# A change to a kernel

A Trainium2 kernel in Tile. Each change is traced through the code before it is run; then its result is given, and at the end why.

## The inputs

From the reference program:

~~~python
kernel_name = 'mk_recurrent_d1_jaxref_r8_95ae8a'
_drawn_inputs = setup_inputs
def setup_inputs(seed: int=0):
    np.random.seed(seed)
    _w = jnp.asarray
    def _L0_attn_setup():
        import jax, jax.numpy as jnp
        import numpy as np
        D_MODEL, N_HEADS, LATENT, ROPE = (512, 128, 64, 64)
        HEAD_DIM = D_MODEL // N_HEADS
        B, S = (2, 128)
        key = jax.random.key(seed)
        ks = jax.random.split(key, 9)
        def w(k, i, o):
            return jax.random.normal(k, (i, o), dtype=jnp.float32) * (1.0 / np.sqrt(i))
        return {'x': jax.random.normal(ks[0], (B, S, D_MODEL), dtype=jnp.float32), 'Wq_down': w(ks[1], D_MODEL, LATENT), 'Wq_up': w(ks[2], LATENT, N_HEADS * HEAD_DIM), 'Wq_rope': w(ks[3], D_MODEL, N_HEADS * ROPE), 'Wkv_down': w(ks[4], D_MODEL, LATENT), 'Wk_up': w(ks[5], LATENT, N_HEADS * HEAD_DIM), 'Wv_up': w(ks[6], LATENT, N_HEADS * HEAD_DIM), 'Wk_rope': w(ks[7], D_MODEL, ROPE), 'Wo': w(ks[8], N_HEADS * HEAD_DIM, D_MODEL)}
    _L0_attn_in = _L0_attn_setup()
    def _L0_ffn_setup():
        import jax, jax.numpy as jnp
        import numpy as np
        LORA_SCALING = 1.0 / 2.0
        def _qlora_linear(x, wq, A, B):
            w = jnp.tile(wq, (1, 4))
            base = x @ w.T
            lora = x @ A.T @ B.T
            return base + lora * LORA_SCALING
        key = jax.random.key(seed)
        ks = jax.random.split(key, 10)
        d, h, r = (512, 1376, 2)
        return {'x': jax.random.normal(ks[0], (16, 1, d), dtype=jnp.float32), 'w1q': jax.random.normal(ks[1], (h, d // 4), dtype=jnp.float32) * 0.02, 'a1': jax.random.normal(ks[2], (r, d), dtype=jnp.float32) * 0.02, 'b1': jax.random.normal(ks[3], (h, r), dtype=jnp.float32) * 0.02, 'w3q': jax.random.normal(ks[4], (h, d // 4), dtype=jnp.float32) * 0.02, 'a3': jax.random.normal(ks[5], (r, d), dtype=jnp.float32) * 0.02, 'b3': jax.random.normal(ks[6], (h, r), dtype=jnp.float32) * 0.02, 'w2q': jax.random.normal(ks[7], (d, h // 4), dtype=jnp.float32) * 0.02, 'a2': jax.random.normal(ks[8], (r, h), dtype=jnp.float32) * 0.02, 'b2': jax.random.normal(ks[9], (d, r), dtype=jnp.float32) * 0.02}
    _L0_ffn_in = _L0_ffn_setup()
    _d = {'L0_attn_x': _L0_attn_in['x'], 'L0_attn_Wq_down': _L0_attn_in['Wq_down'], 'L0_attn_Wq_up': _L0_attn_in['Wq_up'], 'L0_attn_Wq_rope': _L0_attn_in['Wq_rope'], 'L0_attn_Wkv_down': _L0_attn_in['Wkv_down'], 'L0_attn_Wk_up': _L0_attn_in['Wk_up'], 'L0_attn_Wv_up': _L0_attn_in['Wv_up'], 'L0_attn_Wk_rope': _L0_attn_in['Wk_rope'], 'L0_attn_Wo': _L0_attn_in['Wo'], 'L0_ffn_w1q': _L0_ffn_in['w1q'], 'L0_ffn_a1': _L0_ffn_in['a1'], 'L0_ffn_b1': _L0_ffn_in['b1'], 'L0_ffn_w3q': _L0_ffn_in['w3q'], 'L0_ffn_a3': _L0_ffn_in['a3'], 'L0_ffn_b3': _L0_ffn_in['b3'], 'L0_ffn_w2q': _L0_ffn_in['w2q'], 'L0_ffn_a2': _L0_ffn_in['a2'], 'L0_ffn_b2': _L0_ffn_in['b2']}
    _x0 = _d['L0_attn_x']
    _d['L0_attn_x'] = jax.random.normal(jax.random.fold_in(jax.random.key(seed), 1), (8, 256, 512), dtype=_x0.dtype)
    del _x0
    return _d
def setup_inputs(seed=0):
    import zlib
    import numpy as np
    out = dict(_drawn_inputs(seed))
    spreads = {}
    factors = {}
    for name, (base, spread) in spreads.items():
        noise = np.random.default_rng([zlib.crc32(name.encode()), seed]).standard_normal(out[name].shape)
        drawn = base * np.exp(spread * noise) if base else spread * noise
        out[name] = jnp.asarray(drawn.astype(out[name].dtype))
    for name, factor in factors.items():
        out[name] = (out[name] * factor).astype(out[name].dtype)
    return out
~~~

## The kernel

This version passes the check below. Parts that the changes do not touch are left out, as marked.

~~~python
from contextlib import ExitStack
import concourse.bass as bass
import concourse.tile as tile
from concourse import mybir
from concourse.bass import ds
from concourse.masks import make_identity
from concourse._compat import with_exitstack
F32 = mybir.dt.float32
I32 = mybir.dt.int32
AF = mybir.ActivationFunctionType
ALU = mybir.AluOpType
AX = mybir.AxisListType
PSUM = bass.MemoryType.PSUM
P = 128
B, S, D = 8, 256, 512
NT = B * S
KT = D // P
H, HD, R, LAT = 128, 4, 64, 64
NG, NI = 8, 8
TB = 512
NTB = NT // TB
F = 1376
FQ = F // 4
CH = [(0, 128), (128, 128), (256, 88)]
NCH = 11
EPS = 1e-5
QSCALE = float((HD + R) ** -0.5)
@with_exitstack
def mla_ffn_gate_kernel(
# ... lines 30 to 38 left out
    kmask: bass.AP,
    w1t: bass.AP,
    w3t: bass.AP,
    a13: bass.AP,
    b13: bass.AP,
    w2t: bass.AP,
    a2: bass.AP,
    b2: bass.AP,
    out: bass.AP,
):
    nc = tc.nc
    ctx.enter_context(tc.manual_schedule())
    def pool(name, bufs, stack=ctx, **kw):
        return stack.enter_context(tc.tile_pool(name=name, bufs=bufs, **kw))
    const = pool("const", 1)
    ident = const.tile([P, P], F32, name="ident")
    make_identity(nc, ident)
    wup_sb = const.tile([P, 4, P], F32, name="wup_sb")
    wv_sb = const.tile([P, 4, P], F32, name="wv_sb")
    mask_sb = const.tile([P, 8], F32, name="mask_sb")
    sides_sb = const.tile([P, 2], F32, name="sides_sb")
    vpads = [const.tile([P, 8, 4, 32], F32, name=f"vpad{n}") for n in range(2)]
    dram = pool("dram", 1, space=bass.MemoryType.DRAM)
    xs_d = [dram.tile([P, 7, 2, S], F32, name=f"xs_d{n}") for n in range(NTB)]
    cs_d = [dram.tile([P, TB], F32, name=f"cs_d{n}") for n in range(NTB)]
    krs_d = [dram.tile([R, TB], F32, name=f"kr_d{n}") for n in range(NTB)]
    sums_d = [dram.tile([P, 4, 2, P], F32, name=f"sums_d{n}") for n in range(32)]
    gates_d = [dram.tile([P, D], F32, name=f"gate_d{n}") for n in range(NT // P)]
    actp = pool("act", 4)
    wp = pool("wrope", 2)
    qcp = pool("qc", 2)
    qrp = pool("qr", 4)
    vp = pool("v", 2)
    wsp = pool("wsum", 2)
    xsp = pool("xsum", 1)
    qtp = pool("qt", 1)
    ps_all = pool("ps", 8, space=PSUM)
    def bank(name):
        return ps_all.tile([P, 512], F32, tag="b", name=name)
# ... lines 78 to 81 left out
    def load_act(b):
        if b < B:
            acts[b] = actp.tile([P, 3, S], F32, tag="act", name=f"act_{b}")
            cols = ds(b % 2 * S, S)
            nc.sync.dma_start(out=acts[b][:, 0, :], in_=cs_d[b // 2][:, cols])
            kr = krs_d[b // 2].rearrange("(a i) s -> i a s", a=2)[:, :, cols]
            for r in range(4):
                nc.sync.dma_start(out=acts[b][32 * r : 32 * r + 32, 1:3, :], in_=kr)
    def load_rope(j):
        if j < units:
            t = wp.tile([P, KT, 4 * R], F32, tag="w", name=f"w_{j}")
            sg, u = j // 4 % 8, j % 4
            nc.sync.dma_start(out=t, in_=w_rope[sg, u // 2][:, :, ds(u % 2 * 4 * R, 4 * R)])
            ropes[j] = t
    def sum_w(j):
        if j < units:
            t = wsp.tile([P, 4, 2, P], F32, tag="ws", name=f"ws_{j}")
            if j < 32:
# ... lines 100 to 103 left out
                nc.gpsimd.tensor_sub(t[:, 3], q(0, 1), t[:, 1])
                nc.sync.dma_start(out=sums_d[j], in_=t)
            else:
                nc.sync.dma_start(out=t, in_=sums_d[j % 32])
            wsums[j] = t
    def sum_x(p, xnT):
        q = lambda k, e: xnT[:, 2 * k : 2 * k + 2, ds(e * S, S)]
        for i, of in ((0, q(0, 0)), (1, q(1, 0)), (2, q(1, 1))):
            nc.sync.dma_start(out=xs_d[p][:, i], in_=of)
        t = {i: xsp.tile([P, 2, S], F32, tag=f"x{i}", name=f"xt{i}_{p}") for i in range(3, 7)}
        for i, one, two in (
            (3, q(0, 1), q(0, 0)),
            (4, q(1, 1), t[3]),
            (5, q(1, 1), q(0, 1)),
            (6, q(1, 0), t[4]),
        ):
            nc.gpsimd.tensor_sub(t[i], one, two)
            nc.sync.dma_start(out=xs_d[p][:, i], in_=t[i])
    def load_xs(p):
        if p < B // 2:
            xsums[p] = {}
            for i in (0, 4, 5, 3, 1, 6, 2):
                xsums[p][i] = xsp.tile([P, 2, S], F32, tag=f"x{i}", name=f"x{i}_{p}")
                nc.sync.dma_start(out=xsums[p][i], in_=xs_d[p][:, i])
    def on_columns(to, w, x, start, stop):
        for t in range(4):
            tile_ = slice(32 * t, 32 * t + 32)
            nc.tensor.matmul(to[tile_], w[:, tile_], x, start=start, stop=stop, skip_group_check=True)
    def product(bank_, w, x, first):
        for c in range(2):
            on_columns(bank_, w[:, c], x[:, c], first and c == 0, c == 1)
    class Project:
        def __init__(self, j):
            self.j = j
            self.n, self.u = 2 * (j // 4), j % 4
            w, self.s = ropes[j], wsums[j]
            self.a = lambda a, k: w[:, 2 * k : 2 * k + 2, a::2]
            self.x = xsums[j // 32]
            if self.u == 0:
                for n in (self.n, self.n + 1):
                    qrs[n] = qrp.tile([P, 2, 8, 4, 32], F32, tag="qr", name=f"qr_{n}")
            self.banks = []
            self.e = [qtp.tile([P, S], F32, tag=f"e{i}", name=f"e{i}_{j}") for i in range(4)]
        def out(self, a, e):
            return qrs[self.n + e][:, a, :, self.u, :]
        def split(self, t):
            return t.rearrange("p (q i) -> p q i", i=32)
        def first(self):
            for i, (w, x) in enumerate(
                ((self.a(0, 0), 0), (self.s[:, 1], 4), (self.s[:, 2], 5), (self.s[:, 0], 3))
            ):
                self.banks.append(bank(f"q{i}_{self.j}")[:, 0:S])
                product(self.banks[i], w, self.x[x], True)
        def take(self, i):
            nc.scalar.copy(self.e[i], self.banks[i])
        def join(self):
            m1, m6, m7, m5 = self.e
            nc.gpsimd.tensor_add(m6, m6, m1)
            nc.gpsimd.tensor_add(m7, m7, m6)
            nc.gpsimd.tensor_add(self.out(1, 1), self.split(m7), self.split(m5))
        def second(self):
            for i, w, x in ((0, self.a(0, 1), 1), (2, self.a(1, 1), 6), (3, self.s[:, 3], 2)):
                product(self.banks[i], w, self.x[x], False)
            nc.scalar.copy(self.out(0, 0), self.split(self.banks[0]))
        def end(self):
            nc.vector.tensor_add(self.out(1, 0), self.split(self.e[1]), self.split(self.banks[2]))
            nc.vector.tensor_add(self.out(0, 1), self.split(self.e[1]), self.split(self.banks[3]))
        def all(self):
            self.first()
            for i in (0, 2, 3, 1):
                self.take(i)
            self.join()
            self.second()
            self.end()
    class Prepare:
        def __init__(self, p, g):
            self.p, self.g = p, g
            self.qk = [bank(f"q{'qk'[k]}_{p}_{g}") for k in range(2)]
            for t in range(4):
                to = slice(32 * t, 32 * t + 32)
                for e in range(2):
                    for k in range(2):
                        rows = slice(64 * k, 64 * k + 64)
                        nc.tensor.matmul(
                            self.qk[k][to, ds(e * S, S)],
                            wup_sb[rows, g, to],
                            acts[2 * p + e][rows, 0, :],
                            start=True,
                            stop=True,
                        )
        def take(self):
            qc = qcp.tile([P, 2, S], F32, tag="qc", name=f"qc_{self.p}_{self.g}")
            nc.scalar.copy(qc.rearrange("p e s -> p (e s)"), self.qk[0])
            kc = qcp.tile([P, 2, S], F32, tag="kc", name=f"kc_{self.p}_{self.g}")
            nc.scalar.mul(kc.rearrange("p e s -> p (e s)"), self.qk[1], QSCALE)
            for e in range(2):
                qks[2 * self.p + e, self.g] = qc[:, e], kc[:, e]
    def spread(n):
        b, sg = blocks[n]
        qcm = qcp.tile([P, 8, 4, 32], F32, tag="qcm", name=f"qcm_{n}")
        nc.gpsimd.tensor_mul(
            qcm,
            qks[b, sg // 2][0].rearrange("p (q i) -> p q i", i=32).unsqueeze(2).to_broadcast([P, 8, 4, 32]),
            mask_sb[:, ds(4 * (sg % 2), 4)].unsqueeze(1).unsqueeze(3).to_broadcast([P, 8, 4, 32]),
        )
        qcms[n] = qcm
    def values(b):
        vall = vp.tile([P, 8, 8, 4, HD], F32, tag="vall", name=f"vall_{b}")
        flat = vall.rearrange("p k s r d -> p (k s r d)")
        for half in range(2):
            ps = bank(f"vps_{b}_{half}")
            for k in range(4):
                for t in range(4):
                    nc.tensor.matmul(
                        ps[32 * t : 32 * t + 32, ds(k * P, P)],
                        acts[b][:, 0, ds((4 * half + k) * 32, 32)],
                        wv_sb[:, t, :],
                        start=True,
                        stop=True,
                    )
            nc.scalar.copy(flat[:, ds(half * 512, 512)], ps)
        valls[b] = vall
    def place_values(n):
        b, sg = blocks[n]
        vpad = vpads[sg % 2]
        for t in range(4):
            rows = slice(32 * t, 32 * t + 32)
            nc.gpsimd.tensor_copy(vpad[rows, :, :, 8 * t + 4 * (sg % 2) :][..., :4], valls[b][rows, :, sg])
        vpad_of[n] = vpad
    def first_phase(between):
        st = ExitStack()
        fw = pool("fw", 1, st)
        wdn_sb = fw.tile([P, KT, P], F32, name="wdn_sb")
        ck_sb = fw.tile([P, KT, P], F32, name="ck_sb")
        cks_sb = fw.tile([P, 1], F32, name="cks_sb")
        w1_sb = fw.tile([P, NCH, P], F32, name="w1_sb")
        w3_sb = fw.tile([P, NCH, P], F32, name="w3_sb")
        b13_sb = fw.tile([98, NCH, P], F32, name="b13_sb")
        w2_sb = fw.tile([P, 3, D], F32, name="w2_sb")
        a2_sb = fw.tile([P, 4, 3, 32], F32, name="a2_sb")
        f1 = pool("f1", 1, st)
        f2 = pool("f2", 2, st)
        xts, xns, xnT, xsum, mids = {}, {}, {}, {}, {}
        def load_x(tb):
            xts[tb] = []
            for n in range(4):
                t = f1.tile([P, D], F32, tag="xt", name=f"xt_{tb}_{n}", bufs=6)
                nc.sync.dma_start(out=t, in_=x[ds(tb * TB + n * P, P), :])
                xts[tb].append(t)
        def load_chunks(to, of):
            of = of.rearrange("p (q f) -> p q f", q=4)
            nc.sync.dma_start(
                out=to[:, 0:8].rearrange("p (q n) m -> p q (n m)", q=4), in_=of[:, :, 0:256]
            )
            nc.sync.dma_start(out=to[:, 8:11, 0:88], in_=of[:, 0:3, 256:344])
            nc.sync.dma_start(
                out=to[:, 8:10, 96:128],
                in_=of[:, 3, 256:320].rearrange("p (m i) -> p m i", m=2),
            )
            nc.sync.dma_start(out=to[:, 10, 96:120], in_=of[:, 3, 320:344])
        for t in (w1_sb, w3_sb, b13_sb):
            nc.gpsimd.memset(t[:, 8:11, 88:96], 0.0)
            nc.gpsimd.memset(t[:, 10, 120:128], 0.0)
        load_x(0)
        with tc.tile_pool(name="ckr", bufs=1) as ckr:
            kr_raw = ckr.tile([P, KT, R], F32, name="kr_raw")
            a_raw = ckr.tile([P, KT, 34], F32, name="a_raw")
            nc.sync.dma_start(out=kr_raw, in_=w_kr.rearrange("(c p) m -> p c m", p=P)[:, :, 0:R])
            nc.sync.dma_start(out=a_raw, in_=a13.rearrange("(c p) m -> p c m", p=P))
            nc.gpsimd.memset(ck_sb, 0.0)
            nc.gpsimd.memset(cks_sb, QSCALE)
            kr_eo = kr_raw.rearrange("p c (h i a) -> p c h i a", h=2, a=2)
            for j in range(4):
                nc.gpsimd.memset(cks_sb[32 * j : 32 * j + 2], 0.5)
                nc.gpsimd.tensor_copy(
                    ck_sb[:, :, ds(32 * j, 2)], a_raw[:, :, ds(32 * (j % 2), 2)]
                )
                nc.gpsimd.tensor_copy(
                    ck_sb[:, :, ds(32 * j + 2, 16)], kr_eo[:, :, j % 2, :, j // 2]
                )
        nc.sync.dma_start(out=wdn_sb, in_=w_down.rearrange("(c p) m -> p c m", p=P))
        for n in range(2):
            for k in range(2):
                load_chunks(
                    b13_sb[64 * n + 32 * k : 64 * n + 32 * k + 2], b13[32 * k : 32 * k + 2, :]
                )
        load_chunks(w1_sb, w1t)
        load_chunks(w3_sb, w3t)
        load_x(1)
        def norm(tb):
            mv = f2.tile([P, 4, 2], F32, tag="mv", name=f"mv_{tb}")
            for n in range(4):
                s6 = f2.tile([P, 6], F32, tag="st", name=f"st_{tb}_{n}")
                nc.vector.bn_stats(s6, xts[tb][n])
                nc.vector.bn_aggr(mv[:, n, :], s6)
            ve = f2.tile([P, 4], F32, tag="ve", name=f"ve_{tb}")
            nc.vector.tensor_scalar_add(ve, mv[:, :, 1], EPS)
            i0 = f2.tile([P, 4], I32, tag="i0", name=f"i0_{tb}")
            nc.vector.tensor_single_scalar(i0, ve.bitcast(I32), 1, ALU.logical_shift_right)
            r0 = f2.tile([P, 4], I32, tag="r0", name=f"r0_{tb}")
            nc.vector.tensor_scalar(r0, i0, -1.0, float(0x5F3759DF), ALU.mult, ALU.add)
            r = r0.bitcast(F32)
            e = f2.tile([P, 4], F32, tag="e", name=f"e_{tb}")
            for step in range(3):
                new = f2.tile([P, 4], F32, tag=f"r{step}", name=f"r_{tb}_{step}")
                if tb == 0:
                    nc.vector.scalar_tensor_tensor(e, r, -0.5, r, ALU.mult, ALU.mult)
                    nc.vector.scalar_tensor_tensor(e, e, 1.0, ve, ALU.mult, ALU.mult)
                    nc.vector.scalar_tensor_tensor(new, e, 1.5, r, ALU.add, ALU.mult)
                else:
                    nc.gpsimd.tensor_mul(e, r, r)
                    nc.gpsimd.tensor_mul(e, e, ve)
                    nc.gpsimd.tensor_scalar(e, e, -0.5, 1.5, ALU.mult, ALU.add)
                    nc.gpsimd.tensor_mul(new, e, r)
                r = new
            off = f2.tile([P, 4], F32, tag="off", name=f"off_{tb}")
            if tb:
                nc.gpsimd.tensor_mul(off, mv[:, :, 0], r)
                nc.gpsimd.tensor_scalar(off, off, -1.0, None, ALU.mult)
            return mv, r, off
        def norm_rest(tb, mv, rstd, off):
            xns[tb] = xts[tb]
            for n, xn in enumerate(xts[tb]):
                one = rstd[:, n : n + 1]
                if tb:
                    nc.scalar.activation(xn, xn, AF.Identity, bias=off[:, n : n + 1], scale=one)
                else:
                    nc.vector.tensor_scalar(xn, xn, mv[:, n, 0:1], one, ALU.subtract, ALU.mult)
        def turn(tb):
            a = f1.tile([P, KT, TB], F32, tag="act1", name=f"act1_{tb}")
            xnT[tb] = a
            for n in range(4):
                pt = bank(f"xpt_{tb}_{n}")
                for c in range(KT):
                    nc.tensor.transpose(pt[:, ds(c * P, P)], xns[tb][n][:, ds(c * P, P)], ident)
                pt = pt.rearrange("p (c s) -> p c s", c=KT)
                if n % 2 == 0:
                    nc.scalar.copy(a[:, 0:KT, ds(n * P, P)], pt)
                else:
                    nc.vector.tensor_copy(a[:, 0:KT, ds(n * P, P)], pt)
            xs = f2.tile([P, TB], F32, tag="xs", name=f"xs_{tb}")
            xs2 = f1.tile([P, TB], F32, tag="tmp", name=f"xs2_{tb}")
            nc.vector.tensor_add(xs, a[:, 0, :], a[:, 1, :])
            nc.gpsimd.tensor_add(xs2, a[:, 2, :], a[:, 3, :])
            nc.vector.tensor_add(xs, xs, xs2)
            xsum[tb] = xs
        def over_xn(tb, name, weights):
            ps = bank(f"{name}_{tb}")
            for cols in (ds(0, S), ds(S, S)) if name == "pm" and tb == 0 else (ds(0, TB),):
                for c in range(KT):
                    on_columns(
                        ps[:, cols], weights[:, c, :], xnT[tb][:, c, cols], c == 0, c == KT - 1
                    )
            return ps
        def narrow(tb):
            mid = f2.tile([P, TB], F32, tag="mid", name=f"mid_{tb}")
            nc.vector.tensor_scalar_mul(mid, over_xn(tb, "pm", ck_sb), cks_sb[:, 0:1])
            mids[tb] = mid
            for j in range(4):
                nc.sync.dma_start(
                    out=krs_d[tb][ds(16 * j, 16), :], in_=mid[32 * j + 2 : 32 * j + 18, :]
                )
        def down(tb):
            c = f1.tile([P, TB], F32, tag="tmp", name=f"c_{tb}")
            nc.scalar.copy(c, over_xn(tb, "pp", wdn_sb))
            nc.sync.dma_start(out=cs_d[tb], in_=c)
            sum_x(tb, xnT[tb])
        sets, hTs, h4s, mid2ps = {}, {}, {}, {}
        def pair(u):
            return [2 * (i % 4) + i // 4 if i < 8 else i for i in range(2 * u, min(2 * u + 2, NCH))]
        def low(tb, u):
            sets[tb, u] = []
            for i, c in enumerate(pair(u)):
                for k in range(2):
                    ps = bank(f"p{'xy'[k]}_{tb}_{u}_{i}")
                    r = slice(64 * i + 32 * k, 64 * i + 32 * k + 2)
                    nc.tensor.matmul(
                        ps, b13_sb[r, c], mids[tb][r], start=True, stop=False, skip_group_check=True
                    )
                    sets[tb, u].append(ps)
        def main(tb, u):
            n = u // 2
            if u % 2 == 0:
                hTs[tb, n] = f2.tile([P, 4, TB], F32, tag="hT", name=f"hT_{tb}_{n}")
            h = hTs[tb, n]
            for i, c in enumerate(pair(u)):
                px, py = sets[tb, u][2 * i : 2 * i + 2]
                on_columns(px, w1_sb[:, c], xsum[tb], False, True)
                on_columns(py, w3_sb[:, c], xsum[tb], False, True)
                gate = f2.tile([P, TB], F32, tag="gate", name=f"gate_{tb}_{u}_{i}")
                nc.scalar.activation(gate, px, AF.Silu)
                if c < 8:
                    nc.vector.tensor_mul(h[:, c // 2, :], gate, py)
                else:
                    m = c - 8
                    nc.vector.tensor_mul(h[0:96, m, :], gate[0:96], py[0:96])
                    nc.vector.tensor_mul(
                        h[32 * m : 32 * m + 32, 3, :], gate[96:128], py[96:128]
                    )
        def fold(tb, n):
            rows = CH[n][1]
            h = hTs[tb, n]
            if n == 0:
                h4s[tb] = f1.tile([P, 3, TB], F32, tag="h4", name=f"h4_{tb}")
            if n == 2:
                nc.gpsimd.memset(h4s[tb][64:96, n, :], 0.0)
            h4 = h4s[tb][:rows, n, :]
            h4b = f1.tile([P, TB], F32, tag="h4b", name=f"h4b_{tb}_{n}")
            nc.gpsimd.tensor_add(h4, h[:rows, 0, :], h[:rows, 1, :])
            nc.gpsimd.tensor_add(h4b[:rows], h[:rows, 2, :], h[:rows, 3, :])
            nc.gpsimd.tensor_add(h4, h4, h4b[:rows])
        def low_out(tb, n):
            rows = CH[n][1]
            h = hTs.pop((tb, n))
            if n == 0:
                mid2ps[tb] = bank(f"pm2_{tb}")
            for q in range(4):
                nc.tensor.matmul(
                    mid2ps[tb][32 * q : 32 * q + 32, :],
                    a2_sb[:rows, q, n, :],
                    h[:rows, q, :],
                    start=(n == 0),
                    stop=(n == 2),
                )
            if n == 2:
                m2 = mid2ps.pop(tb)
                to = h4s[tb][96:128, n, :]
                nc.scalar.mul(to, m2[0:32], 0.5)
                for q in range(1, 4):
                    nc.vector.scalar_tensor_tensor(
                        to, m2[32 * q : 32 * q + 32], 0.5, to, ALU.mult, ALU.add
                    )
        def gate_out(tb):
            pfs = [bank(f"pf_{tb}_{n}") for n in range(4)]
            for ks in ((0, 1), (2,)):
                for n in range(4):
                    for k in ks:
                        on_columns(
                            pfs[n], h4s[tb][:, k, ds(n * P, P)], w2_sb[:, k, :], k == 0, k == 2
                        )
            for n in range(4):
                gs = f2.tile([P, D], F32, tag="gs", name=f"gs_{tb}_{n}")
                nc.scalar.activation(gs, pfs[n], AF.Silu)
                nc.sync.dma_start(out=gates_d[4 * tb + n], in_=gs)
        idle = bank("idle")
        for n in range(48):
            nc.tensor.transpose(idle[:, ds(n % 4 * P, P)], ident, ident)
        norm_rest(0, *norm(0))
        turn(0)
        narrow(0)
        between(0)
        for to, of in ((a2_sb, a2), (w2_sb, w2t), (w2_sb[96:98, 2, :], b2[0:2, :])):
            nc.sync.dma_start(out=to, in_=of)
        down(0)
        for tb in range(NTB):
            more = tb + 1 < NTB
            for u in range(6):
                low(tb, u)
                main(tb, u)
                if u in (2, 4):
                    fold(tb, u // 2 - 1)
                    low_out(tb, u // 2 - 1)
                if u == 1 and more:
                    stats = norm(tb + 1)
                if u == 4 and more:
                    norm_rest(tb + 1, *stats)
                if u == 1 and tb + 2 < NTB:
                    load_x(tb + 2)
                if tb == NTB - 2 and u == 1:
                    between(1)
                if u == 5:
                    fold(tb, 2)
                if not more:
                    between(u + 2)
            if more:
                turn(tb + 1)
                low_out(tb, 2)
                narrow(tb + 1)
                down(tb + 1)
            else:
                low_out(tb, 2)
            gate_out(tb)
        nc.scalar.activation(cks_sb, cks_sb, AF.Exp)
        between(8)
        st.close()
    def set_up():
        raw = qrp.tile([P, 2, 8, 4, 32], F32, tag="qr", name="raw")
        raw = raw.rearrange("p a q u i -> p (a q u i)")
        up_raw, v_raw = raw[:, 0 : 8 * P], raw[:, 8 * P : 8 * P + H * HD]
        nc.sync.dma_start(out=up_raw, in_=w_up.rearrange("l g m -> l (g m)"))
        nc.sync.dma_start(out=v_raw[64:128, :], in_=w_v)
        for t in range(4):
            nc.sync.dma_start(out=mask_sb[32 * t : 32 * t + 32, :], in_=kmask[0:32, :])
        nc.gpsimd.memset(wv_sb[0:64], 0.0)
        up = up_raw.rearrange(
            "l (g h u z j i d) -> l g h u z j i d", g=4, h=2, u=2, z=2, i=2, d=HD
        )
        vr = v_raw.rearrange("l (s u j i d) -> l s u j i d", s=8, u=2, i=2, d=HD)
        for r in range(4):
            for h in range(2):
                to = slice(32 * r + 16 * h, 32 * r + 16 * h + 16)
                of = up[:, :, h, r % 2, 0, :, r // 2, :]
                nc.gpsimd.tensor_copy(wup_sb[:, :, to].rearrange("l g (j d) -> l g j d", d=HD), of)
            for t in range(4):
                nc.gpsimd.tensor_copy(
                    wv_sb[64:128, t, :].rearrange("l (s r d) -> l s r d", s=8, d=HD)[:, :, r],
                    vr[64:128, :, r % 2, t, r // 2, :],
                )
        nc.vector.tensor_reduce(
            sides_sb, mask_sb.rearrange("p (n e) -> p e n", e=2), AX.X, ALU.add
        )
        for n, v in enumerate(vpads):
            nc.gpsimd.memset(v, 0.0)
            for t in range(4):
                nc.gpsimd.memset(v[32 * t : 32 * t + 32, :, :, 8 * t + 4 - 4 * n :][..., :4], 1.0)
    def between(step):
        if step == 0:
            set_up()
        elif step == 1:
            load_act(0)
            load_act(1)
            for j in range(2):
                load_rope(j)
        elif step == 2:
            load_xs(0)
            for j in range(2):
                sum_w(j)
            Prepare(0, 0).take()
            spread(0)
        elif step == 3:
            values(0)
            values(1)
            place_values(0)
        elif step < 8:
            Project(step - 4).all()
            load_rope(step - 2)
            if step < 6:
                sum_w(step - 2)
        else:
            sum_w(4)
            sum_w(5)
            load_act(2)
            load_act(3)
# ... lines 547 to 551 left out
    wo_sb = w2p.tile([P, KT, D], F32, name="wo_sb")
    wo = w_o.rearrange("(c e u t i d) m -> e u t i d c m", e=2, u=2, t=4, i=2, d=HD)
    for r in range(4):
        for t in range(4):
            for e in range(2):
                p = 32 * r + 8 * t + 4 * e
                nc.sync.dma_start(out=wo_sb[p : p + 4], in_=wo[e, r % 2, t, r // 2])
    tp = pool("pt", 3)
    scs, nmxs, prs, pts, accs, outT = {}, {}, {}, {}, {}, {}
    def score(n, f):
        b, sg = blocks[n]
        qcm, qr, kc, a = qcms[n], qrs[n], qks[b, sg // 2][1], acts[b]
        sc = [bank(f"sc_{n}_{f}_{r}").rearrange("p (h k) -> p h k", h=2) for r in range(4)]
        for part in range(3):
            for h in range(2):
                q = 2 * f + h
                for r in range(4):
                    rows = slice(32 * r, 32 * r + 32)
                    if part == 0:
                        lhs, rhs = qcm[rows, q], kc[rows, :]
                    else:
                        lhs, rhs = qr[rows, part - 1, q], a[rows, part, :]
                    nc.tensor.matmul(
                        sc[r][:, h, :],
                        lhs.rearrange("p t i -> p (t i)"),
                        rhs,
                        start=(part == 0 and h == 0),
                        stop=(part == 2),
                        skip_group_check=True,
                    )
        scs[n, f] = sc
    def maxima(n, f):
        nmx = smp.tile([P, 4, 2], F32, tag="nmx", name=f"nmx_{n}_{f}")
        for r in range(4):
            nc.vector.tensor_reduce(nmx[:, r, :], scs[n, f][r], AX.X, ALU.max, negate=True)
        nmxs[n, f] = nmx
    def exponentials(n, f, r):
        p = prp.tile([P, 2, S], F32, tag="pr", name=f"pr_{n}_{f}_{r}")
        for h in range(2):
            nc.scalar.activation(
                p[:, h, :], scs[n, f][r][:, h, :], AF.Exp, bias=nmxs[n, f][:, r, h : h + 1]
            )
        prs[n, f, r] = p
    def transpose(n, f, r):
        if f % 2 == 0:
            pts[n, f // 2, r] = tp.tile([P, 8, 4, 32], F32, tag=f"pt{r}", name=f"pt_{n}_{f}_{r}")
        nc.vector.transpose(
            pts[n, f // 2, r].rearrange("p k q i -> p q k i")[:, ds(2 * (f % 2), 2)],
            prs.pop((n, f, r)).rearrange("p h (k j) -> p h k j", j=32),
        )
# ... lines 602 to 618 left out
    def gather(n, cols=ds(0, S)):
        b, sg = blocks[n]
        if n not in accs:
            accs[n] = [
                smp.tile([P, S], F32, tag=f"acc{what}{sg % 2}{b % 2}", name=f"acc{what}_{n}", bufs=1)
# ... lines 624 to 634 left out
    def normalize(n, cols=ds(0, S)):
        b, sg = blocks[n]
        x, y = accs[n - 2]
        if sg == 1 and b not in outT:
            outT[b] = op.tile([P, 4, S], F32, tag="outT", name=f"outT_{b}", bufs=3)
        if n not in recs:
            recs[n] = smp.tile([P, S], F32, tag="rec", name=f"rec_{n}", bufs=1)
# ... lines 642 to 649 left out
    def load_out(b, n, spare=False):
        g, xr = (
            prp.tile([P, D], F32, tag="pr", name=f"{what}_{b}_{n}")
            if spare
            else op.tile([P, D], F32, tag=what, name=f"{what}_{b}_{n}", bufs=1)
            for what in ("g", "xr")
        )
        nc.sync.dma_start(out=g, in_=gates_d[2 * b + n])
        nc.sync.dma_start(out=xr, in_=x[ds(b * S + n * P, P), :])
        gxs[b, n] = g, xr
    pos = {}
    def put(b, n, chunks):
        if (b, n) not in pos:
            pos[b, n] = bank(f"po_{b}_{n}")
        for c in chunks:
            on_columns(
                pos[b, n], outT[b][:, c, ds(n * P, P)], wo_sb[:, c, :], c == 0, c == KT - 1
            )
    def give(b, n, engine=nc.gpsimd, parts=1):
        g, xr = gxs.pop((b, n))
        for i in range(parts):
            cols = ds(i * (D // parts), D // parts)
            nc.vector.tensor_mul(g[:, cols], pos[b, n][:, cols], g[:, cols])
            engine.tensor_add(g[:, cols], g[:, cols], xr[:, cols])
            nc.sync.dma_start(out=out[ds(b * S + n * P, P), cols], in_=g[:, cols])
    def finish(b, n):
        put(b, n, range(KT))
        give(b, n)
# ... lines 678 to 775 left out
    def upper(w):
        o = np.zeros((LAT, NG, 2, 64), f)
        o[..., :32] = w.reshape(LAT, NG, 2, 32)
        return o.reshape(LAT, NG, P)
# ... lines 780 to 786 left out
    b13 = np.zeros((34, F), f)
# ... lines 788 to 811 left out
def kernel(**inputs):
# ... lines 813 to 818 left out
    for name, a in _layouts(inputs).items():
        a = _np.ascontiguousarray(a)
        arrays[f"in_{name}_dram"] = a
        args.append(nc.dram_tensor(f"in_{name}_dram", a.shape, F32, kind="ExternalInput").ap())
    args.append(nc.dram_tensor("out_0_dram", (NT, D), F32, kind="ExternalOutput").ap())
# ... lines 824 to 828 left out
~~~

## The check

Each version is built for the chip and then run in the instruction-level simulator with its race detector on. The run must end, and the outputs must be finite and agree with the reference within bounds. A version can fail by a data race, a semaphore race, a deadlock, NaN or inf, wrong values, a read of memory that it has not written, or a refusal by the build. The simulator fills memory that was never written with NaN and refuses most reads of bytes that still belong to an earlier tile. Tile gives a tile its slot at its first write; tiles of one tag take their slots in the order in which the code first writes them, while other ready work may be reordered; a deadlock over slots is found when the kernel is built. The race detector takes semaphore waits and drains, with what follows from them, as order. Queue order serves between TensorE's matmuls and transposes, except in the row-tile case below; on another engine it does not order a compute instruction's write after an earlier compute instruction's read, whatever the distance. It also counts as data races, when nothing orders them, two engines on one PSUM bank and 32-partition quadrant, reads included; two matmuls from different row tiles of one tiling mode into one bank and quadrant; and two Pool instructions in which different Q7 cores both read or both write the same 16 partitions, the cores being counted from each operand's start partition. A wait on an engine's compute instruction covers its earlier compute instructions. Most reads of SBUF or PSUM bytes last written under another tensor's name are refused, padding included.

## Change 1, to the kernel above

~~~diff
--- before.py
+++ after.py
@@ -61,6 +61,7 @@
     dram = pool("dram", 1, space=bass.MemoryType.DRAM)
     xs_d = [dram.tile([P, 7, 2, S], F32, name=f"xs_d{n}") for n in range(NTB)]
     cs_d = [dram.tile([P, TB], F32, name=f"cs_d{n}") for n in range(NTB)]
+    low_d = [dram.tile([2, TB], F32, name=f"low_d{n}") for n in range(NTB)]
     krs_d = [dram.tile([R, TB], F32, name=f"kr_d{n}") for n in range(NTB)]
     sums_d = [dram.tile([P, 4, 2, P], F32, name=f"sums_d{n}") for n in range(32)]
     gates_d = [dram.tile([P, D], F32, name=f"gate_d{n}") for n in range(NT // P)]
@@ -238,30 +239,40 @@
         cks_sb = fw.tile([P, 1], F32, name="cks_sb")
         w1_sb = fw.tile([P, NCH, P], F32, name="w1_sb")
         w3_sb = fw.tile([P, NCH, P], F32, name="w3_sb")
-        b13_sb = fw.tile([98, NCH, P], F32, name="b13_sb")
+        bcol_sb = fw.tile([P, 2, NCH], F32, name="bcol_sb")
         w2_sb = fw.tile([P, 3, D], F32, name="w2_sb")
         a2_sb = fw.tile([P, 4, 3, 32], F32, name="a2_sb")
         f1 = pool("f1", 1, st)
         f2 = pool("f2", 2, st)
-        xts, xns, xnT, xsum, mids = {}, {}, {}, {}, {}
+        xts, xns, xnT, xsum, lows = {}, {}, {}, {}, {}
         def load_x(tb):
             xts[tb] = []
             for n in range(4):
                 t = f1.tile([P, D], F32, tag="xt", name=f"xt_{tb}_{n}", bufs=6)
                 nc.sync.dma_start(out=t, in_=x[ds(tb * TB + n * P, P), :])
                 xts[tb].append(t)
-        def load_chunks(to, of):
+        def by_chunks(to, of):
             of = of.rearrange("p (q f) -> p q f", q=4)
-            nc.sync.dma_start(
-                out=to[:, 0:8].rearrange("p (q n) m -> p q (n m)", q=4), in_=of[:, :, 0:256]
-            )
-            nc.sync.dma_start(out=to[:, 8:11, 0:88], in_=of[:, 0:3, 256:344])
-            nc.sync.dma_start(
-                out=to[:, 8:10, 96:128],
-                in_=of[:, 3, 256:320].rearrange("p (m i) -> p m i", m=2),
-            )
-            nc.sync.dma_start(out=to[:, 10, 96:120], in_=of[:, 3, 320:344])
-        for t in (w1_sb, w3_sb, b13_sb):
+            for q in (0, 2):
+                yield (
+                    to[:, 2 * q : 2 * q + 4].rearrange("p (q n) m -> p q (n m)", q=2),
+                    of[:, q : q + 2, 0:256],
+                )
+            yield to[:, 8:11, 0:88], of[:, 0:3, 256:344]
+            yield to[:, 8:10, 96:128], of[:, 3, 256:320].rearrange("p (m i) -> p m i", m=2)
+            yield to[:, 10:11, 96:120], of[:, 3:4, 320:344]
+        def load_chunks(engine, to, of):
+            for one, two in by_chunks(to, of):
+                engine.dma_start(out=one, in_=two)
+        rows = f1.tile([P, 3 * TB], F32, tag="h4", name="rows")[:, 0:F]
+        nc.scalar.dma_start(out=rows[64:65], in_=w1t[0:1, :])
+        nc.scalar.dma_start(out=rows[96:97], in_=w3t[0:1, :])
+        nc.scalar.dma_start(out=rows[0:34], in_=b13)
+        others = f2.tile([P, TB], F32, tag="gate", name="others")[:, 0:P]
+        nc.gpsimd.memset(others, 1.0)
+        nc.gpsimd.memset(others[:, 0:1], 0.0)
+        nc.gpsimd.memset(bcol_sb, 0.0)
+        for t in (w1_sb, w3_sb):
             nc.gpsimd.memset(t[:, 8:11, 88:96], 0.0)
             nc.gpsimd.memset(t[:, 10, 120:128], 0.0)
         load_x(0)
@@ -282,20 +293,19 @@
                     ck_sb[:, :, ds(32 * j + 2, 16)], kr_eo[:, :, j % 2, :, j // 2]
                 )
         nc.sync.dma_start(out=wdn_sb, in_=w_down.rearrange("(c p) m -> p c m", p=P))
-        for n in range(2):
-            for k in range(2):
-                load_chunks(
-                    b13_sb[64 * n + 32 * k : 64 * n + 32 * k + 2], b13[32 * k : 32 * k + 2, :]
-                )
-        load_chunks(w1_sb, w1t)
-        load_chunks(w3_sb, w3t)
+        for k, (w_sb, wt) in enumerate(((w1_sb, w1t), (w3_sb, w3t))):
+            load_chunks(nc.scalar, w_sb[0:1], b13[32 * k : 32 * k + 1, :])
+            load_chunks(nc.sync, w_sb[1:128], wt[1:128, :])
         load_x(1)
+        mvs = {}
+        def norm_part(tb, n):
+            if n == 0:
+                mvs[tb] = f2.tile([P, 4, 2], F32, tag="mv", name=f"mv_{tb}")
+            s6 = f2.tile([P, 6], F32, tag="st", name=f"st_{tb}_{n}")
+            nc.vector.bn_stats(s6, xts[tb][n])
+            nc.vector.bn_aggr(mvs[tb][:, n, :], s6)
         def norm(tb):
-            mv = f2.tile([P, 4, 2], F32, tag="mv", name=f"mv_{tb}")
-            for n in range(4):
-                s6 = f2.tile([P, 6], F32, tag="st", name=f"st_{tb}_{n}")
-                nc.vector.bn_stats(s6, xts[tb][n])
-                nc.vector.bn_aggr(mv[:, n, :], s6)
+            mv = mvs[tb]
             ve = f2.tile([P, 4], F32, tag="ve", name=f"ve_{tb}")
             nc.vector.tensor_scalar_add(ve, mv[:, :, 1], EPS)
             i0 = f2.tile([P, 4], I32, tag="i0", name=f"i0_{tb}")
@@ -316,8 +326,9 @@
                     nc.gpsimd.tensor_scalar(e, e, -0.5, 1.5, ALU.mult, ALU.add)
                     nc.gpsimd.tensor_mul(new, e, r)
                 r = new
-            off = f2.tile([P, 4], F32, tag="off", name=f"off_{tb}")
+            off = None
             if tb:
+                off = f2.tile([P, 4], F32, tag="off", name=f"off_{tb}")
                 nc.gpsimd.tensor_mul(off, mv[:, :, 0], r)
                 nc.gpsimd.tensor_scalar(off, off, -1.0, None, ALU.mult)
             return mv, r, off
@@ -337,15 +348,16 @@
                 for c in range(KT):
                     nc.tensor.transpose(pt[:, ds(c * P, P)], xns[tb][n][:, ds(c * P, P)], ident)
                 pt = pt.rearrange("p (c s) -> p c s", c=KT)
-                if n % 2 == 0:
+                if tb or n % 2 == 0:
                     nc.scalar.copy(a[:, 0:KT, ds(n * P, P)], pt)
                 else:
                     nc.vector.tensor_copy(a[:, 0:KT, ds(n * P, P)], pt)
-            xs = f2.tile([P, TB], F32, tag="xs", name=f"xs_{tb}")
+            xs = [f1.tile([P, TB], F32, tag=f"xs{k}", name=f"xs{k}_{tb}") for k in range(2)]
             xs2 = f1.tile([P, TB], F32, tag="tmp", name=f"xs2_{tb}")
-            nc.vector.tensor_add(xs, a[:, 0, :], a[:, 1, :])
+            nc.vector.tensor_add(xs[0], a[:, 0, :], a[:, 1, :])
             nc.gpsimd.tensor_add(xs2, a[:, 2, :], a[:, 3, :])
-            nc.vector.tensor_add(xs, xs, xs2)
+            nc.vector.tensor_add(xs[0], xs[0], xs2)
+            nc.scalar.copy(xs[1], xs[0])
             xsum[tb] = xs
         def over_xn(tb, name, weights):
             ps = bank(f"{name}_{tb}")
@@ -358,7 +370,13 @@
         def narrow(tb):
             mid = f2.tile([P, TB], F32, tag="mid", name=f"mid_{tb}")
             nc.vector.tensor_scalar_mul(mid, over_xn(tb, "pm", ck_sb), cks_sb[:, 0:1])
-            mids[tb] = mid
+            nc.sync.dma_start(out=low_d[tb], in_=mid[1:34:32, :])
+            lows[tb] = []
+            for k in range(2):
+                t = f1.tile([P, TB], F32, tag=f"low{k}", name=f"low{k}_{tb}")
+                nc.sync.dma_start(out=t, in_=low_d[tb][k : k + 1, :].to_broadcast([P, TB]))
+                lows[tb].append(t)
+                nc.scalar.copy(xsum[tb][k][0:1], mid[32 * k : 32 * k + 1])
             for j in range(4):
                 nc.sync.dma_start(
                     out=krs_d[tb][ds(16 * j, 16), :], in_=mid[32 * j + 2 : 32 * j + 18, :]
@@ -368,38 +386,40 @@
             nc.scalar.copy(c, over_xn(tb, "pp", wdn_sb))
             nc.sync.dma_start(out=cs_d[tb], in_=c)
             sum_x(tb, xnT[tb])
-        sets, hTs, h4s, mid2ps = {}, {}, {}, {}
+        hTs, h4s, mid2ps = {}, {}, {}
         def pair(u):
             return [2 * (i % 4) + i // 4 if i < 8 else i for i in range(2 * u, min(2 * u + 2, NCH))]
-        def low(tb, u):
-            sets[tb, u] = []
-            for i, c in enumerate(pair(u)):
-                for k in range(2):
-                    ps = bank(f"p{'xy'[k]}_{tb}_{u}_{i}")
-                    r = slice(64 * i + 32 * k, 64 * i + 32 * k + 2)
-                    nc.tensor.matmul(
-                        ps, b13_sb[r, c], mids[tb][r], start=True, stop=False, skip_group_check=True
-                    )
-                    sets[tb, u].append(ps)
         def main(tb, u):
             n = u // 2
             if u % 2 == 0:
                 hTs[tb, n] = f2.tile([P, 4, TB], F32, tag="hT", name=f"hT_{tb}_{n}")
             h = hTs[tb, n]
-            for i, c in enumerate(pair(u)):
-                px, py = sets[tb, u][2 * i : 2 * i + 2]
-                on_columns(px, w1_sb[:, c], xsum[tb], False, True)
-                on_columns(py, w3_sb[:, c], xsum[tb], False, True)
-                gate = f2.tile([P, TB], F32, tag="gate", name=f"gate_{tb}_{u}_{i}")
-                nc.scalar.activation(gate, px, AF.Silu)
-                if c < 8:
-                    nc.vector.tensor_mul(h[:, c // 2, :], gate, py)
-                else:
+            chunks = pair(u)
+            gates, ups = [], []
+            for i, c in enumerate(chunks):
+                px, py = (bank(f"p{'xy'[k]}_{tb}_{u}_{i}") for k in range(2))
+                on_columns(px, w1_sb[:, c], xsum[tb][0], True, True)
+                on_columns(py, w3_sb[:, c], xsum[tb][1], True, True)
+                gates.append(f2.tile([P, TB], F32, tag="gate", name=f"gate_{tb}_{u}_{i}"))
+                ups.append((py, h[:, c // 2, :] if i == 0 and u < 5 and c < 8 else py))
+                nc.vector.scalar_tensor_tensor(
+                    gates[i], lows[tb][0], bcol_sb[:, 0, c : c + 1], px, ALU.mult, ALU.add
+                )
+                nc.scalar.activation(gates[i], gates[i], AF.Silu)
+                nc.vector.scalar_tensor_tensor(
+                    ups[i][1], lows[tb][1], bcol_sb[:, 1, c : c + 1], py, ALU.mult, ALU.add
+                )
+            for c, gate, (py, up) in zip(chunks, gates, ups):
+                if c >= 8:
                     m = c - 8
                     nc.vector.tensor_mul(h[0:96, m, :], gate[0:96], py[0:96])
                     nc.vector.tensor_mul(
                         h[32 * m : 32 * m + 32, 3, :], gate[96:128], py[96:128]
                     )
+                elif up is py:
+                    nc.vector.tensor_mul(h[:, c // 2, :], gate, py)
+                else:
+                    nc.gpsimd.tensor_mul(up, gate, up)
         def fold(tb, n):
             rows = CH[n][1]
             h = hTs[tb, n]
@@ -445,11 +465,65 @@
                 gs = f2.tile([P, D], F32, tag="gs", name=f"gs_{tb}_{n}")
                 nc.scalar.activation(gs, pfs[n], AF.Silu)
                 nc.sync.dma_start(out=gates_d[4 * tb + n], in_=gs)
-        idle = bank("idle")
-        for n in range(48):
-            nc.tensor.transpose(idle[:, ds(n % 4 * P, P)], ident, ident)
+        def warm(count):
+            idle = bank(f"idle{count}")
+            for n in range(count):
+                nc.tensor.transpose(idle[:, ds(n % 4 * P, P)], ident, ident)
+        warm(16)
+        firsts = []
+        spots = [(slice(0, 3), slice(0, 88)), (slice(0, 2), slice(96, 128)), (slice(2, 3), slice(96, 120))]
+        for k in range(2):
+            to = f2.tile([P, 4, TB], F32, tag="hT", name=f"first_{k}")
+            to = to.rearrange("p a m -> p (a m)")[:, 0 : NCH * P].rearrange("p (c m) -> p c m", m=P)
+            of = slice(64 + 32 * k, 65 + 32 * k)
+            for i, (one, two) in enumerate(by_chunks(to, rows[of])):
+                if i < 2:
+                    ps = bank(f"first_{k}_{i}").rearrange("p (q m) -> p q m", q=2)
+                else:
+                    if i == 2:
+                        third = bank(f"first_{k}_2")[:, 0 : 3 * P]
+                        third = third.rearrange("p (c m) -> p c m", m=P)
+                    ps = third[:, spots[i - 2][0], spots[i - 2][1]]
+                nc.tensor.matmul(
+                    ps, others[of], two, start=True, stop=True, skip_group_check=True
+                )
+                nc.scalar.copy(one, ps)
+            firsts.append(to)
+        for k in range(2):
+            ps = bank(f"bcol{k}")
+            r = slice(32 * k, 32 * k + 2)
+            second = ident[r, 32 * k + 1 : 32 * k + 2]
+            for c in range(NCH):
+                q, n = (c // 2, c % 2) if c < 8 else (c - 8, 2)
+                one = rows[r, ds(q * FQ + n * P, CH[n][1])]
+                nc.tensor.matmul(ps[0 : CH[n][1], c : c + 1], one, second, start=True, stop=True)
+                if c >= 8:
+                    m = 32 if c < 10 else 24
+                    one = rows[r, ds(3 * FQ + 256 + 32 * (c - 8), m)]
+                    nc.tensor.matmul(
+                        ps[96 : 96 + m, c : c + 1], one, second, start=True, stop=True
+                    )
+            for p_, c_ in (
+                (slice(0, P), slice(0, 8)),
+                (slice(0, 88), slice(8, 11)),
+                (slice(96, 128), slice(8, 10)),
+                (slice(96, 120), slice(10, 11)),
+            ):
+                nc.scalar.copy(bcol_sb[p_, k, c_], ps[p_, c_])
+        warm(8)
+        def less_first(k):
+            w_sb = (w1_sb, w3_sb)[k]
+            for one, two in (
+                (w_sb[:, 0:8], firsts[k][:, 0:8]),
+                *((w_sb[:, 8:11][:, a, b], firsts[k][:, 8:11][:, a, b]) for a, b in spots),
+            ):
+                nc.gpsimd.tensor_sub(one, one, two)
+        for n in range(4):
+            norm_part(0, n)
         norm_rest(0, *norm(0))
+        less_first(0)
         turn(0)
+        less_first(1)
         narrow(0)
         between(0)
         for to, of in ((a2_sb, a2), (w2_sb, w2t), (w2_sb[96:98, 2, :], b2[0:2, :])):
@@ -458,12 +532,13 @@
         for tb in range(NTB):
             more = tb + 1 < NTB
             for u in range(6):
-                low(tb, u)
                 main(tb, u)
                 if u in (2, 4):
                     fold(tb, u // 2 - 1)
                     low_out(tb, u // 2 - 1)
-                if u == 1 and more:
+                if u < 4 and more:
+                    norm_part(tb + 1, u)
+                if u == 3 and more:
                     stats = norm(tb + 1)
                 if u == 4 and more:
                     norm_rest(tb + 1, *stats)
@@ -477,8 +552,8 @@
                     between(u + 2)
             if more:
                 turn(tb + 1)
+                narrow(tb + 1)
                 low_out(tb, 2)
-                narrow(tb + 1)
                 down(tb + 1)
             else:
                 low_out(tb, 2)
~~~

### Trace

1. Hunks.
- `low_d`: a new DRAM tile [2, TB].
- `b13_sb` gives way to `bcol_sb`; `by_chunks` splits the loads; `rows` uses tag h4 and `others` tag gate.
- Row 0 of `w1_sb`/`w3_sb` is loaded from `b13`, rows 1:128 from the weights; `norm_part` is split out.
- `off` exists only for tb > 0.
- `turn`: two tiles xs0 and xs1, one slot each.
- `narrow`: broadcast tiles low0 and low1; row 0 of xs is overwritten.
- `low` is removed; `main` starts its own groups, VectorE writes `py`, Pool multiplies.
- Set-up: `first_k` (tag hT), `bcol` banks, `less_first`.
- Loop: statistics spread over u = 0..3; `narrow` moves before `low_out`.

2. Is the arithmetic kept? `norm_rest` subtracts the mean over all 512 features, so xs summed over 128 partitions is zero up to rounding. Then the sum of w[p]·xs[p] equals the sum over p ≥ 1 of (w[p] − w[0])·xs[p]. `others[of]` is [1, 128], all ones with column 0 zeroed, so `first_k` holds w[0] on partitions 1..127 and 0 on partition 0. `tensor_sub` therefore leaves the `b13[32 * k]` row intact. Row 0 of xs becomes `mid[32 * k]`, the first rank, already scaled by 0.5 in `cks_sb`. The second rank is `mid` rows 1 and 33 times `bcol_sb`. Both terms of the removed K = 2 matmul are present.

3. Do chunk indices agree? `(q n)` gives c = 2q + n, and `q, n = (c // 2, c % 2)` inverts it: c = 0 reads column 0, c = 5 reads 2·344 + 128 = 816. For c = 10, q = 2 reads 88 columns from 944 onto partitions 0:88, and 24 columns from 1032 + 256 + 64 = 1352 onto 96:120, ending at 1376 = F. This is the layout of `to[:, 10:11, 96:120]`. `second` for k = 1 is `ident[32:34, 33]` = (0, 1), selecting row 33. `_layouts` is partly left out; the diff does not touch it.

4. Are unwritten bytes read under the new names?
- `rows`: written on 0:34, 64 and 96; read on 0:2, 32:34, 64 and 96.
- `first_k`: chunks 0:8 and the three `spots` are written; `less_first` reads exactly those.
- `bcol{k}` bank: the four copied rectangles match the matmul outputs.
- `bcol_sb`: `memset(bcol_sb, 0.0)` covers 88:96 and 120:128.
- `w1_sb`/`w3_sb` padding: the memsets span all 128 partitions, row 0 included.
- xs1 is written whole by `nc.scalar.copy(xs[1], xs[0])`.
- `off = None` is not touched on the tb = 0 branch of `norm_rest`.
No gap turns up.

5. PSUM flags and row tiles. Every new matmul has start and stop set. The Trainium skill, "PSUM — Partial Sum Buffer", states that a starting matmul clears bits, not data, so earlier columns of `bcol{k}` and `third` survive. `on_columns(px, ..., True, True)` opens each quadrant once. Banks `first_0_*` take row tile 64 only, `first_1_*` 96, `bcol0` 0, `bcol1` 32, so no bank mixes row tiles. Nine banks are requested up to `bcol1`, which reuses either the idle bank (full-array transposes, another tiling mode) or a bank released by a ScalarE copy. In `third`, ScalarE reads alternate with TensorE writes inside one tile, a pair of two engines that Tile serialises.

6. `main` by hand. u = 0: c = 0, 2; `up` for i = 0 is `h[:, 0, :]`, written by VectorE and then multiplied on Pool with two SBUF operands. For i = 1 `up is py`, and `h[:, 1, :]` comes from VectorE. u = 1 fills 2 and 3; u = 2, 3 repeat this for c = 1, 3, 5, 7. u = 4 has c = 8, 9, both with `py`; u = 5 has c = 10 alone. Each `scalar_tensor_tensor` has one PSUM tensor input, its PSUM output is fp32, and its SBUF operands start at partition 0. Only TensorE and VectorE now touch `px` and `py`, joined by a read-after-write dependency.

7. Same-engine neighbours. ScalarE reads xs0 in `turn` and writes `xsum[tb][0][0:1]` in `narrow`. Queue order does not cover that write after a read. Both accesses are to one pool tile, and Tile tracks such dependencies per tile and emits the semaphores. All new Pool operands start at partition 0, so core numbering agrees with that of `fold`'s reads of `h[:rows]`.

8. Slots. hT has 2 slots: `first_0` and `first_1` fill both and are freed by `less_first(0)` and `less_first(1)`, which precede `main(0, 0)`. `rows` frees the h4 slot after the bcol matmuls, long before `fold(0, 0)`. `others` frees its gate slot after the first matmuls. Each u takes two gates, and both are consumed in the second loop of the same u. xs0, xs1, low0 and low1 are rewritten only after `main(tb, 5)`. Banks: four per u plus `pm2`; at the end of tb, `pm2` and `pm` are live together, well under 8.

9. Queue blocking. xt has 6 slots, so the last two loads of `load_x(tb + 2)` hold the sync queue until `turn(tb + 1)`. `norm_part(tb + 1, u)` needs only tiles of `load_x(tb + 1)`, whose tail waited on `turn(tb)`. The weight loads that `less_first` needs are issued before `load_x(1)`, and the `low_d` transfers come after the `turn` concerned. At u = 3 `norm_part` precedes `norm`, so all four columns of `mv` exist. No wait points forward in the program.

10. New transfers. `mid[1:34:32, :]` steps partitions in dim 0. The Trainium skill, "DMA: Bandwidth & Descriptors", says the partition is taken from dim 0, warns against partition steps in later dims, and allows a source that repeats, which covers the broadcast from `low_d`. It also warns that queue order does not order two transfers; the write and read of `low_d[tb]` are on one pool tile, so Tile inserts the wait. The 127-partition loads run on one engine with at most 381 runs each, far below 65,535.

11. Space: 5632 B of `b13_sb` leave; 4096 B of low tiles and 88 B of `bcol_sb` arrive; xs stays at 4096 B. The total shrinks.

12. Weighing. No fault follows from the printed lines. The riskiest new accesses are the read of `bcol_sb` and the weight padding, closed by `memset(bcol_sb, 0.0)` and the full-height memsets, and the overwrite of xs row 0, closed by tile dependencies. A residual risk is a refusal of the strided-partition transfer or the one-column fp32 matmuls, on which the Trainium skill does not say more. The version is expected to pass.

Verdict before the run: it passes the check (chance of passing: 77 in 100).

### Result

The version passed the check. It also gave the right result on a Trainium2 chip.

## Why change 1 passed

A near version failed with a data race:

~~~text
PsumBankConflict: PSUM bank conflict (core 0): PE WRITE(bcol_297) and the earlier PE WRITE(bcol_297) both use PSUM bank 3, partitions 0-31, and nothing orders them: the earlier instruction is PE instruction #39 and engine PE is only synchronized with PE instructions through #25. PSUM collision: two Tensor Engine matmuls from different row tiles (stationary operands at SBUF partitions 0 and 32, tiling mode 32x128) write the same PSUM bank quadrant (partitions 0-87 and 0-127) without ordering. The PE array runs different row tiles of one tiling mode concurrently; on trn2 this is NRT error 1004 (PSUM_COLLISION) at 4 or more fp32 columns per matmul and silently wrong sums at 1-2 columns.
[cut]
~~~

From that version to this one:

~~~diff
--- before.py
+++ after.py
@@ -466,6 +466,6 @@
                 nc.scalar.activation(gs, pfs[n], AF.Silu)
                 nc.sync.dma_start(out=gates_d[4 * tb + n], in_=gs)
-        idle = bank("idle")
         def warm(count):
+            idle = bank(f"idle{count}")
             for n in range(count):
                 nc.tensor.transpose(idle[:, ds(n % 4 * P, P)], ident, ident)
@@ -490,6 +490,6 @@
                 nc.scalar.copy(one, ps)
             firsts.append(to)
-        ps = bank("bcol")[:, 0 : 2 * NCH].rearrange("p (k c) -> p k c", k=2)
         for k in range(2):
+            ps = bank(f"bcol{k}")
             r = slice(32 * k, 32 * k + 2)
             second = ident[r, 32 * k + 1 : 32 * k + 2]
@@ -497,18 +497,18 @@
                 q, n = (c // 2, c % 2) if c < 8 else (c - 8, 2)
                 one = rows[r, ds(q * FQ + n * P, CH[n][1])]
-                nc.tensor.matmul(ps[0 : CH[n][1], k, c : c + 1], one, second, start=True, stop=True)
+                nc.tensor.matmul(ps[0 : CH[n][1], c : c + 1], one, second, start=True, stop=True)
                 if c >= 8:
                     m = 32 if c < 10 else 24
                     one = rows[r, ds(3 * FQ + 256 + 32 * (c - 8), m)]
                     nc.tensor.matmul(
-                        ps[96 : 96 + m, k, c : c + 1], one, second, start=True, stop=True
+                        ps[96 : 96 + m, c : c + 1], one, second, start=True, stop=True
                     )
-        for p_, c_ in (
-            (slice(0, P), slice(0, 8)),
-            (slice(0, 88), slice(8, 11)),
-            (slice(96, 128), slice(8, 10)),
-            (slice(96, 120), slice(10, 11)),
-        ):
-            nc.scalar.copy(bcol_sb[p_, :, c_], ps[p_, :, c_])
+            for p_, c_ in (
+                (slice(0, P), slice(0, 8)),
+                (slice(0, 88), slice(8, 11)),
+                (slice(96, 128), slice(8, 10)),
+                (slice(96, 120), slice(10, 11)),
+            ):
+                nc.scalar.copy(bcol_sb[p_, k, c_], ps[p_, c_])
         warm(8)
         def less_first(k):
~~~

The weakest place is the set-up loop that fills `bcol_sb`. With `r = slice(32 * k, 32 * k + 2)` the stationary operand `rows[r, ...]` starts at partition 0 for k = 0 and at 32 for k = 1, which are two row tiles. The deciding rule comes from the message and agrees with the Trainium skill, "PSUM — Partial Sum Buffer": matmuls from different row tiles of one tiling mode may not write one bank and quadrant unordered, and TensorE queue order does not order them.

The line that keeps it right is `ps = bank(f"bcol{k}")` inside the k loop, which gives each row tile its own tile.

The near version took one `bank("bcol")` before the loop and split it by columns. Its message names `bcol_297`, bank 3, stationary operands at partitions 0 and 32, and outputs on 0-87 and 0-127. That is likely an 88-row chunk (c ≥ 8) of k = 0 against a 128-row chunk of k = 1. Its copies into `bcol_sb` came after both passes, so no ScalarE read of the bank stood between them. The outputs are one column wide, the case for which the message gives silently wrong sums on trn2; the near version on a chip is not run.

The trace in hindsight. Step 5 decided it: each `first_k` and `bcol{k}` bank takes one row tile, the separation that the near version lacked. Step 8 is false in one count: u = 5 has c = 10 alone, so it takes one gate and two banks, not two and four; the smaller number does not change the step's conclusion. Step 3 left `_layouts` unseen and rested on the diff not touching it. Steps 7 and 10 rested on Tile's tracking of dependencies per tile, and steps 8 and 9 on the schedule following program order; the run found no race and no deadlock. The result settles both doubts of step 12: the build accepted `mid[1:34:32, :]` and the one-column matmuls, and the chip run gave the right result with them.

To carry over. When added matmuls take operands from different start partitions (here 0 and 32), check that each row tile writes its own PSUM tile; disjoint columns of one bank and quadrant do not separate them.
